# A change to a kernel

A Trainium2 kernel in Tile. Each change is traced through the code before it is run; then its result is given, and at the end why.

## The inputs

From the reference program:

~~~python
kernel_name = 'mk_gnn_resnorm_d2_gnn_r8_4a3870'
~~~

The reference program's inputs, by name, type and shape:

~~~text
x: float32 [12500, 64]
src: int32 [200000]
dst: int32 [200000]
edge_attr_32: float32 [200000, 32]
edge_type_8: int32 [200000]
L0_gnn_u: float32 [16, 32]
L0_gnn_W1: float32 [192, 64]
L0_gnn_b1: float32 [64]
L0_gnn_W2: float32 [160, 64]
L0_gnn_b2: float32 [64]
L1_gnn_fc_weight: float32 [8, 64, 64]
L1_gnn_attn_weight: float32 [8, 128, 1]
~~~

## The kernel

This version passes the check below.

~~~python
from contextlib import ExitStack
import concourse.bass as bass
import concourse.tile as tile
from concourse import mybir
from concourse._compat import with_exitstack
from concourse.bass import ds
from concourse.ap import dram_disjoint_views
from concourse.masks import make_identity
F32 = mybir.dt.float32
BF16 = mybir.dt.bfloat16
I32 = mybir.dt.int32
AF = mybir.ActivationFunctionType
OP = mybir.AluOpType
AX = mybir.AxisListType
ENG = mybir.EngineType
PSUM = bass.MemoryType.PSUM
N, E, D, DE, NR = 12500, 200000, 64, 32, 8
P = 125
EC = 128
NT = N // P
KS = 4
RE = KS * EC
S = 2
K = S * KS
RQ = 4
NCE = -(-E // EC)
NRE = -(-NCE // KS)
NRUN = -(-NRE // RQ) * RQ
NC = NRUN * KS
NG = -(-NRE // S)
W = 96
NWIN = (N + W - 1) // W
GX = 5
FIRST = 90
NSL = NG - FIRST
LAST = 6
NPT, JT, JQ = 5, 20, 4
NP = 128 * JT
MID = 3
NTAB = NPT * NP
NQ1 = 4
Q = 3 * NR + 1
C = D + 1
EPS = 1e-5
@with_exitstack
def gnn_kernel(ctx: ExitStack, tc, x, xT, xP, src, dstp, dst, et, eaT, u, W1, b1, W2, b2, fc, aw, out):
    nc = tc.nc
    consts = ctx.enter_context(tc.tile_pool(name="consts", bufs=1))
    keep = ctx.enter_context(tc.tile_pool(name="keep", bufs=1))
    dram = ctx.enter_context(tc.tile_pool(name="dram", bufs=1, space=bass.MemoryType.DRAM))
    fixed = ctx.enter_context(tc.tile_pool(name="fixed", bufs=1, space=PSUM))
    a_tab = dram.tile([NTAB, D], F32, name="a_tab")
    b_tab = dram.tile([NTAB, D], F32, name="b_tab")
    z_tab = dram.tile([N * NR, D + 1], F32, name="z_tab")
    d_tab = dram.tile([N + W, Q], BF16, name="d_tab")
    x1_tab = dram.tile([N, D], F32, name="x1_tab")
    bases = dram.tile([3, NRUN], F32, name="bases")
    rel_tab = dram.tile([NRUN, RE], BF16, name="rel_tab")
    views = {"z": z_tab, "d": d_tab, "x1": x1_tab, "out": out}
    views = {name: [*dram_disjoint_views(t[:, :], LAST), t[:, :]] for name, t in views.items()}
    def place(name, i=None):
        return views[name][max(-1, i - NG + LAST) if i is not None else -1]
    def gather(to, table, idx, chunks):
        for k in range(chunks):
            nc.gpsimd.indirect_dma_start(
                out=to[:, k, :], out_offset=None, in_=table[:, :],
                in_offset=bass.IndirectOffsetOnAxis(ap=idx[:, k:k + 1], axis=0))
        if chunks < to.shape[1]:
            nc.gpsimd.memset(to[:, chunks:, :], 0.0)
    nodes = ctx.enter_context(ExitStack())
    npool = nodes.enter_context(tc.tile_pool(name="nodes", bufs=1))
    xa = npool.tile([2 * D, NTAB], F32, name="xa")
    bpool = nodes.enter_context(tc.tile_pool(name="sources", bufs=12))
    def rows_of(table, idx, n, chunks):
        bg = bpool.tile([EC, n * KS, D], F32, name="bg")
        gather(bg, table, idx, chunks)
        return bg
    with (
        tc.tile_pool(name="pre", bufs=1) as pre,
        tc.tile_pool(name="pre_ps", bufs=1, space=PSUM) as pps,
        tc.manual_schedule(),
    ):
        NQ = NRUN // RQ
        part = [slice(k * NP, (k + 1) * NP) for k in range(NPT)]
        half = [slice(k * NP // 2, (k + 1) * NP // 2) for k in range(NPT)]
        src_h = keep.tile([EC, GX * K], I32, name="src_h")
        nc.sync.dma_start(src_h, src[:, :GX * K])
        w1x = consts.tile([2 * D, 2, D], F32, name="w1x")
        for h in range(2):
            nc.scalar.dma_start(w1x[h * D:(h + 1) * D], W1[0:2 * D, :].rearrange("(s i) o -> i s o", s=2))
        u0 = consts.tile([DE, 1], F32, name="u0")
        nc.scalar.dma_start(u0, u[0:1, :].rearrange("o c -> c o"))
        w1u = consts.tile([DE, D], F32, name="w1u")
        nc.scalar.dma_start(w1u, W1[2 * D + DE:, :])
        c1 = consts.tile([128, D], F32, name="c1")
        nc.scalar.dma_start(c1, b1.partition_broadcast(128))
        dg = pre.tile([NQ, RQ, RE], I32, name="dg")
        nc.sync.dma_start(dg, dst.rearrange("(q r) e -> q r e", r=RQ))
        for k in range(NPT):
            (nc.scalar if k == 0 or k % 2 else nc.sync).dma_start(xa[:, half[k]], xP[:, half[k]])
        w2u = consts.tile([DE, D], F32, name="w2u")
        nc.sync.dma_start(w2u, W2[2 * D:, :])
        c2 = consts.tile([P, D], F32, name="c2")
        nc.sync.dma_start(c2, b2.partition_broadcast(P))
        w1e = consts.tile([128, D], F32, name="w1e")
        nc.sync.dma_start(w1e[W:, :], W1[2 * D:2 * D + DE, :])
        dst_i = keep.tile([EC, NC], I32, name="dst_i")
        nc.sync.dma_start(dst_i, dstp)
        src_i = keep.tile([EC, NC], I32, name="src_i")
        nc.sync.dma_start(src_i, src)
        ident = consts.tile([128, 128], F32, name="ident")
        make_identity(nc, ident)
        none = consts.tile([128, 1], F32, name="none")
        nc.vector.memset(none, 0.0)
        iota = consts.tile([128, 128], F32, name="iota")
        nc.gpsimd.iota(iota, pattern=[[1, 128]], base=0, channel_multiplier=0,
                       allow_small_or_imprecise_dtypes=True)
        iota_p = consts.tile([128, 1], F32, name="iota_p")
        nc.gpsimd.iota(iota_p, pattern=[[0, 1]], base=0, channel_multiplier=1,
                       allow_small_or_imprecise_dtypes=True)
        steps = consts.tile([128, NWIN], F32, name="steps")
        nc.gpsimd.iota(steps, pattern=[[W, NWIN]], base=0, channel_multiplier=0,
                       allow_small_or_imprecise_dtypes=True)
        firsts = consts.tile([P, NT], F32, name="firsts")
        nc.gpsimd.iota(firsts, pattern=[[P, NT]], base=0, channel_multiplier=0,
                       allow_small_or_imprecise_dtypes=True)
        paces = consts.tile([1, NSL], F32, name="paces")
        nc.gpsimd.iota(paces, pattern=[[P, NSL]], base=0, channel_multiplier=0,
                       allow_small_or_imprecise_dtypes=True)
        own_rows = [rows_of(x, src_h[:, g * K:(g + 1) * K], S, K) for g in range(GX)]
        eps = consts.tile([P, 1], F32, name="eps")
        nc.vector.memset(eps, EPS)
        one_f = consts.tile([1, 1], F32, name="one_f")
        nc.vector.memset(one_f, 1.0)
        ones_row = consts.tile([1, W], BF16, name="ones_row")
        nc.vector.memset(ones_row, 1.0)
        dqs = []
        for j in range(2):
            t = keep.tile([P, Q], BF16, name=f"dq{j}")
            nc.vector.memset(t[:, 3 * NR:], 1.0)
            dqs.append(t)
        zero_q = pre.tile([W, Q], BF16, name="zero_q")
        nc.vector.memset(zero_q, 0.0)
        lo = [pre.tile([1, 2 * NG], F32, name=f"lo{i}") for i in range(2)]
        for t in lo:
            nc.vector.memset(t, float(N))
        up = [pre.tile([1, 2 * NSL], F32, name=f"up{i}") for i in range(2)]
        for t in up:
            nc.vector.memset(t, float(P))
        nc.sync.dma_start(d_tab[N:, :], zero_q)
        minus_p = consts.tile([128, 1], F32, name="minus_p")
        nc.vector.tensor_scalar_mul(minus_p, iota_p, -1.0)
        psc = fixed.tile([128, 512], F32, name="psc")
        nc.vector.tensor_copy(psc[:, :W], iota[:, :W])
        iota_n, iota_r = psc[:EC, :W], psc[:EC, :NR]
        def common(c, wu):
            n = c.shape[0]
            ps = pps.tile([128, D], F32, name="ps_c", tag="ps_ab0", bufs=3)
            nc.tensor.matmul(ps[:n], u0.to_broadcast([DE, n]), wu, start=True, stop=True)
            nc.vector.tensor_add(c, c, ps[:n])
        low = pre.tile([NQ, RQ], F32, name="low")
        nc.vector.tensor_reduce(low, dg, AX.X, OP.min)
        nc.sync.dma_start(bases[0].rearrange("(q r) -> q r", r=RQ), low)
        base_b = keep.tile([EC, NRUN], F32, name="base_b")
        nc.sync.dma_start(base_b, bases[0].partition_broadcast(EC))
        dr = pre.tile([NQ, RQ, RE], BF16, name="dr")
        nc.vector.tensor_sub(dr, dg, low.unsqueeze(2).to_broadcast([NQ, RQ, RE]))
        nc.sync.dma_start(rel_tab.rearrange("(q r) e -> q r e", r=RQ), dr)
        high = pre.tile([NQ, RQ], F32, name="high")
        nc.vector.tensor_reduce(high, dg, AX.X, OP.max)
        nc.vector.tensor_sub(high, high, low)
        past = pre.tile([NQ, RQ, NWIN], F32, name="past")
        nc.vector.tensor_tensor(past, steps[:NQ, None, :].to_broadcast([NQ, RQ, NWIN]),
                                high.unsqueeze(2).to_broadcast([NQ, RQ, NWIN]), OP.is_le)
        count = pre.tile([NQ, RQ], F32, name="count")
        nc.vector.tensor_reduce(count, past, AX.X, OP.add)
        nc.sync.dma_start(bases[1].rearrange("(q r) -> q r", r=RQ), count)
        begun = pre.tile([NQ, RQ, NT], F32, name="begun")
        nc.vector.tensor_tensor(begun, firsts[:NQ, None, :].to_broadcast([NQ, RQ, NT]),
                                low.unsqueeze(2).to_broadcast([NQ, RQ, NT]), OP.is_le)
        at = pre.tile([NQ, RQ], F32, name="at")
        nc.vector.tensor_reduce(at, begun, AX.X, OP.add)
        nc.vector.tensor_scalar(at, at, -1.0, float(P), OP.add, OP.mult)
        nc.sync.dma_start(bases[2].rearrange("(q r) -> q r", r=RQ), at)
        both = pre.tile([1, 3, NRUN], F32, name="both")
        nc.sync.dma_start(both, bases.rearrange("(o s) r -> o s r", o=1))
        common(c1, w1u)
        def tables(k):
            b_k = pre.tile([128, JT, D], F32, name="b_s", bufs=3)
            a_k = pre.tile([128, JT, D], F32, name="a_s", bufs=3)
            for i in range(0, JT // 2, JQ):
                n = min(JQ, JT // 2 - i)
                ps = [pps.tile([128, JQ, 2, D], F32, name=f"ps_ab{h}", bufs=3) for h in range(2)]
                for j in range(n):
                    at = k * NP // 2 + (i + j) * 128
                    for h in range(2):
                        rows = slice(h * D, (h + 1) * D)
                        nc.tensor.matmul(ps[h][:, j, :, :], xa[rows, at:at + 128], w1x[rows, :, :], start=True, stop=True)
                for h in range(2):
                    mine = slice(2 * i + h, 2 * (i + n), 2)
                    nc.scalar.copy(b_k[:, mine, :], ps[h][:, :n, 1, :])
                    nc.vector.tensor_add(a_k[:, mine, :], ps[h][:, :n, 0, :], c1[:, None, :].to_broadcast([128, n, D]))
            nc.scalar.dma_start(b_tab[part[k], :].rearrange("(p j) d -> p j d", j=JT), b_k)
            nc.sync.dma_start(a_tab[part[k], :].rearrange("(p j) d -> p j d", j=JT), a_k)
            nc.scalar.copy(xa[D:, half[k]], none[D:].to_broadcast([D, NP // 2]))
            nc.scalar.copy(xa[D:, half[NPT - 1].stop:][:, half[k]], none[D:].to_broadcast([D, NP // 2]))
        for k in range(MID):
            tables(k)
        aws = []
        for j in range(4):
            t = npool.tile([128, S, D], F32, name=f"aw{j}")
            nc.scalar.copy(t[W:, :, :], w1e[W:, None, :].to_broadcast([DE, S, D]))
            aws.append(t)
        et_i = keep.tile([EC, NC], I32, name="et_i")
        w2x = consts.tile([2 * D, D], F32, name="w2x")
        fcw = consts.tile([2 * D, NR, D], F32, name="fcw")
        wsd = consts.tile([D, 2, NR], F32, name="wsd")
        awb = consts.tile([D, 2, NR, D], F32, name="awb")
        loads = [(et_i, et), (w2x, W2[0:2 * D, :]), *((fcw[h * D:(h + 1) * D], fc.rearrange("r i o -> i r o")) for h in range(2))]
        loads += [(awb[:, s, :, :], aw[:, s * D:(s + 1) * D].partition_broadcast(D)) for s in range(2)]
        loads += [(xa[:D, p:p + 2500], xT[:, p:p + 2500]) for p in range(0, N, 2500)]
        rel = keep.tile([EC, NC], F32, name="rel")
        nc.vector.tensor_sub(
            rel.rearrange("p (r k) -> p r k", k=KS), dst_i.rearrange("p (r k) -> p r k", k=KS),
            base_b.unsqueeze(2).to_broadcast([EC, NRUN, KS]))
        row_i = keep.tile([EC, NC], I32, name="row_i")
        def later():
            nc.vector.scalar_tensor_tensor(row_i, src_i, float(NR), et_i, OP.mult, OP.add)
            for s in range(2):
                nc.vector.tensor_mul(awb[:, s, :, :], awb[:, s, :, :], fcw[:D])
                nc.vector.tensor_reduce(wsd[:, s, :], awb[:, s, :, :], AX.X, OP.add)
        base_row = keep.tile([1, NRUN], I32, name="base_row")
        count_row = keep.tile([1, NRUN], I32, name="count_row")
        rest = keep.tile([1, 1], I32, name="rest")
        slot_row = keep.tile([1, NSL], I32, name="slot_row")
        nc.vector.tensor_copy(base_row, both[:, 0, :])
        nc.vector.tensor_copy(count_row, both[:, 1, :])
        more = pre.tile([1, 1], F32, name="more")
        nc.vector.tensor_reduce(more, both[:, 1, :], AX.X, OP.max)
        one = pre.tile([1, 1], F32, name="one")
        nc.vector.tensor_scalar(one, more, 1.5, None, OP.is_lt)
        nc.vector.tensor_reduce(lo[0][:, :NG - 1], both[:, 2, S:].rearrange("o (g s) -> o g s", s=S), AX.X, OP.min)
        step = 1
        while step < NG:
            nc.vector.tensor_tensor(lo[1][:, :NG], lo[0][:, :NG], lo[0][:, step:step + NG], OP.min)
            lo.reverse()
            step *= 2
        nc.vector.scalar_tensor_tensor(up[0][:, NSL:], lo[0][:, FIRST:NG], one, paces, OP.mult, OP.subtract)
        step = 1
        while step < NSL:
            nc.vector.tensor_tensor(up[1][:, NSL:], up[0][:, NSL:], up[0][:, NSL - step:2 * NSL - step], OP.min)
            up.reverse()
            step *= 2
        done = pre.tile([1, NSL], F32, name="done")
        nc.vector.scalar_tensor_tensor(done, up[0][:, NSL:], float(P), paces, OP.min, OP.add)
        nc.vector.tensor_scalar(rest, done[:, NSL - 1:], float(N), None, OP.is_lt)
        nc.vector.tensor_scalar(slot_row, done, -float(P), 0.0, OP.add, OP.max)
        for k in range(MID, NPT):
            tables(k)
        common(c2, w2u)
    def window_of(row, at, *engines):
        return nc.values_load(row[0:1, at], engines=engines, min_val=0, max_val=N - 1,
                              skip_runtime_bounds_check_because="a destination, so a node")
    def values(row, engine, most):
        return list(nc.values_load_multi_w_load_instructions(
            row, engines=[engine], min_val=0, max_val=most,
            skip_runtime_bounds_check_because="each is of a node")[1])
    def any_left():
        return nc.values_load(rest[0:1, 0:1], min_val=0, max_val=1)
    def anew(edges, node):
        with tc.For_i(0, NRUN) as r:
            n = nc.values_load(count_row[0:1, ds(r, 1)], min_val=1, max_val=NWIN)
            with tc.For_i(0, n) as w:
                edges(r, w)
        with tc.For_i(0, N, P) as n0:
            node(nc.s_assert_within(n0, 0, N - P, skip_runtime_bounds_check_because="the first node of a tile"))
    def spread(psum, row, n):
        if row.shape[0] == W:
            return row
        ps = psum.tile([W, n, 512], F32, name="ps_row")
        for s in range(n):
            nc.tensor.matmul(ps[:, s, :RE], ones_row, row[:, s, :], start=True, stop=True)
        return ps[:, :, :RE]
    def choose(work, rel_of, n, bufs=2):
        oh = work.tile([EC, n * KS, W], F32, name="oh", bufs=bufs)
        nc.vector.tensor_tensor(oh, iota_n[:, None, :].to_broadcast([EC, n * KS, W]),
                                rel_of.unsqueeze(2).to_broadcast([EC, n * KS, W]), OP.is_equal)
        return oh
    def further(work, r, w):
        chunks = ds(r * KS, KS)
        idx = work.tile([EC, KS], I32, name="x_idx")
        nc.vector.tensor_copy(idx, src_i[:, chunks])
        rl = work.tile([EC, KS], F32, name="x_rel")
        nc.vector.tensor_scalar(rl, dst_i[:, chunks], base_b[:, ds(r, 1)], None, OP.subtract)
        nc.vector.tensor_scalar(rl, rl, steps[:, ds(w, 1)], None, OP.subtract)
        row_i = work.tile([1, RE], I32, name="x_row_i")
        nc.sync.dma_start(row_i, dst[ds(r, 1), :])
        nc.vector.tensor_scalar(row_i, row_i, base_b[0:1, ds(r, 1)], None, OP.subtract)
        row = work.tile([1, 1, RE], BF16, name="x_row")
        nc.vector.tensor_scalar(row[:, 0, :], row_i, steps[0:1, ds(w, 1)], None, OP.subtract)
        base = nc.s_assert_within(
            window_of(base_row, ds(r, 1), ENG.DVE, ENG.SP, ENG.Activation) + w * W, 0, N - 1,
            skip_runtime_bounds_check_because="the window holds a destination of the run")
        return idx, rl, row, base
    def sum0(work, psum, n, raw, bg_of, rel_of, row_of, ea_of, wins_of, aw_t, xa=xa):
        row = row_of()
        cb = work.tile([128, n, RE], F32, name="cb", bufs=4)
        nc.sync.dma_start(cb[W:, :, :], ea_of.rearrange("r c e -> c r e"))
        for s, b in enumerate(wins_of(ENG.SP)):
            nc.sync.dma_start(aw_t[:W, s, :], a_tab[ds(b, W), :])
        bg = bg_of()
        yield
        ps_row = spread(psum, row, n)
        if raw:
            bT = work.tile([D, n, RE], F32, name="bT", bufs=3)
            turned = psum.tile([D, n, KS, EC], F32, name="turned")
            for s in range(n):
                for i in range(KS):
                    nc.tensor.transpose(turned[:, s, i, :], bg[:, s * KS + i, :], ident)
                nc.scalar.copy(bT[:, s, :], turned[:, s, :, :].rearrange("d i e -> d (i e)"))
        yield
        nc.vector.tensor_scalar(cb[:W, :, :], ps_row, iota_p[:W], None, OP.is_equal)
        yield
        pm = psum.tile([EC, n * KS, D], F32, name="pm")
        for k in range(n * KS):
            s, i = divmod(k, KS)
            nc.tensor.matmul(pm[:, k, :], cb[:, s, i * EC:(i + 1) * EC], aw_t[:, s, :], start=True, stop=not raw)
            if raw:
                nc.tensor.matmul(pm[:, k, :], bT[:, s, i * EC:(i + 1) * EC], w1x[:D, 1, :], start=False, stop=True)
        oh = choose(work, rel_of, n)
        yield
        msg = work.tile([EC, n * KS, D], F32, name="msg")
        if raw:
            nc.scalar.activation(msg, pm, AF.Relu)
        else:
            nc.vector.tensor_add(msg, pm, bg)
            nc.scalar.activation(msg, msg, AF.Relu)
        yield
        pa = psum.tile([128, n, W], F32, name="pa")
        for k in range(n * KS):
            s, i = divmod(k, KS)
            nc.tensor.matmul(pa[D:, s, :], msg[:, k, :], oh[:, k, :], start=(i == 0), stop=(i == KS - 1))
        yield
        wins = wins_of(ENG.DVE)
        yield
        for s, b in enumerate(wins):
            mine = xa[D:, ds(b, W)]
            nc.vector.tensor_add(mine, mine, pa[D:, s, :])
    def parts(work, v, to, shape):
        rest = work.tile(shape, F32, name="rest")
        nc.vector.tensor_copy(to(0), v)
        nc.vector.tensor_sub(rest, v, to(0))
        nc.vector.tensor_copy(to(1), rest)
        nc.vector.tensor_sub(to(2), rest, to(1))
    def finish0(work, psum, n0_of, dq, xa=xa, i=None, bank="pz"):
        at = n0_of(ENG.SP)
        xn = work.tile([P, D], F32, name="xn", bufs=6)
        nc.sync.dma_start(xn, x[ds(at, P), :])
        yield
        n0 = n0_of(ENG.DVE)
        yield
        xs = work.tile([2 * D, P], F32, name="xs")
        nc.vector.tensor_copy(xs, xa[:, ds(n0, P)])
        yield
        po = psum.tile([P, D], F32, name="po")
        nc.tensor.matmul(po, xs, w2x, start=True, stop=True)
        yield
        y = work.tile([P, D], F32, name="y")
        nc.vector.tensor_add(y, po, c2)
        nc.vector.scalar_tensor_tensor(y, y, 0.0, xn, OP.max, OP.add)
        st = work.tile([P, nc.vector.BN_STATS_DIM], F32, name="ln_st")
        nc.vector.bn_stats(out=st, in_=y)
        mv = work.tile([P, nc.vector.BN_AGGR_DIM], F32, name="ln_mv")
        nc.vector.bn_aggr(out=mv, in_=st)
        v = work.tile([P, 1], F32, name="ln_v1")
        nc.scalar.activation(v, mv[:, 1:2], AF.Sqrt, bias=eps)
        yield
        nc.vector.reciprocal(v, v)
        x1 = work.tile([P, 2, D], F32, name="x1")
        nc.vector.tensor_scalar(x1, y[:, None, :].to_broadcast([P, 2, D]), mv[:, 0:1], v, OP.subtract, OP.mult)
        nc.sync.dma_start(place("x1", i)[ds(at, P), :], x1[:, 0, :])
        yield
        pz = psum.tile([128, 2, 512], F32, name=bank)
        px = pz[:, 1, 256:256 + P]
        nc.tensor.transpose(px, x1.rearrange("p h d -> p (h d)"), ident[:P, :P])
        yield
        x1T = work.tile([2 * D, P], F32, name="x1T")
        nc.vector.tensor_copy(x1T, px)
        yield
        for h in range(2):
            rows = slice(h * D, (h + 1) * D)
            nc.tensor.matmul(pz[:P, h, :256], x1T[rows], fcw[rows, h * NR // 2:(h + 1) * NR // 2, :], start=True, stop=True)
        yield
        pw = psum.tile([P, D], F32, name="pw")
        nc.tensor.matmul(pw[:, :2 * NR], x1T[:D], wsd.rearrange("d s r -> d (s r)"), start=True, stop=True)
        yield
        z = work.tile([P, NR, D + 1], F32, name="z", bufs=3)
        nc.scalar.copy(z[:, :, :D].rearrange("p (h r) d -> p h r d", h=2),
                       pz[:P, :, :256].rearrange("p h (r d) -> p h r d", d=D))
        nc.vector.tensor_copy(z[:, :, D], pw[:, :NR])
        nc.sync.dma_start(
            place("z", i)[ds(at * NR, P * NR), :].rearrange("(p r) c -> p (r c)", r=NR),
            z.rearrange("p r c -> p (r c)"))
        parts(work, pw[:, NR:2 * NR], lambda i: dq[:, i * NR:(i + 1) * NR], [P, NR])
        nc.sync.dma_start(place("d", i)[ds(at, P), :], dq)
    def slot(i):
        return lambda engine: nc.values_load(
            slot_row[0:1, i - FIRST:i - FIRST + 1], engines=[engine], min_val=0, max_val=N - P,
            skip_runtime_bounds_check_because="the first node of a tile")
    def span(g):
        n = min(S, NRE - g * S)
        return n, min(n * KS, NCE - g * K), slice(g * K, g * K + n * KS)
    def row_load(work, g):
        def load():
            n = span(g)[0]
            row = work.tile([W, n, RE], BF16, name="row", bufs=4)
            nc.sync.dma_start(row.rearrange("p s e -> p (s e)"),
                              rel_tab[g * S:g * S + n, :].rearrange("s e -> (s e)").partition_broadcast(W))
            return row
        return load
    def wins_load(g):
        return lambda engine: values(base_row[0:1, g * S:g * S + span(g)[0]], engine, N - 1)
    def all_of(pieces):
        for _ in pieces:
            pass
    class Banks:
        def __init__(self, pool, tags={}, **bufs):
            self.pool, self.tags, self.bufs = pool, tags, bufs
        def tile(self, shape, dt, name):
            return self.pool.tile(shape, dt, name=name, tag=self.tags.get(name, name), bufs=self.bufs.get(name, 1))
    groups, slots = {}, {}
    def group(g):
        if 0 <= g < NG:
            next(groups[g], None)
    def node(i):
        if i in slots:
            next(slots[i], None)
    def in_order(pieces):
        for piece in pieces.split():
            {"g": group, "n": node, "s": scaled}[piece[0]](NG + int(piece[1:]))
    def scaled(i):
        next(scales[i], None)
    with (
        tc.tile_pool(name="l0", bufs=2) as work,
        tc.tile_pool(name="l0_ps", bufs=1, space=PSUM) as pool,
        tc.manual_schedule(),
    ):
        psum = Banks(pool, {"po": "small", "pw": "small", "turned": "pz"})
        for i in range(-3, NG - 2):
            g = i + 3
            if g < NG:
                n, chunks, c = span(g)
                bg_of = (lambda g=g: own_rows[g]) if g < GX else (
                    lambda c=c, n=n, chunks=chunks: rows_of(b_tab, src_i[:, c], n, chunks))
                groups[g] = sum0(work, psum, n, g < GX, bg_of, rel[:, c], row_load(work, g),
                                 eaT[g * S:g * S + n], wins_load(g), aws[g % 4])
            if FIRST <= g < NG:
                slots[g] = finish0(work, psum, slot(g), dqs[g % 2], i=g, bank="ps_row" if g == NG - 1 else "pz")
            group(i + 3)
            if i >= 2 and loads:
                nc.scalar.dma_start(*loads.pop(0))
            if i == 20:
                later()
            node(i + 3)
            node(i - 2)
            group(i)
            node(i - 1)
            node(i - 2)
            group(i)
            group(i + 2)
            group(i)
            node(i)
            node(i - 1)
            node(i - 2)
            node(i - 1)
            group(i)
            node(i)
            node(i - 1)
            group(i + 3)
            group(i + 1)
            node(i)
        in_order("""
            n-4 n-3 n-3 g-2 g-1 g-2 g-2 n-4 g-1 g-2 n-1 n-2 n-2 n-4 g-1 g-1 g-1 n-2 n-1 n-3
            n-2 n-3 n-1 n-3 n-1 n-3 n-2 n-1 n-3 n-2 n-2 n-1 n-1 n-2 n-2 n-2 n-1 n-1 n-1""")
    nodes.close()
    def sums_of(pool):
        acc = pool.tile([C, N + W], F32, name="acc")
        top = pool.tile([C, N + W], F32, name="top")
        for t in (acc, top):
            nc.scalar.copy(t, none[:C].to_broadcast([C, N + W]))
        return acc, top
    sums = ctx.enter_context(ExitStack())
    acc, top = sums_of(sums.enter_context(tc.tile_pool(name="late", bufs=1)))
    def sum1(work, psum, n, chunks, idx, rel_of, et_of, row_of, wins_of, odd=0):
        row = row_of()
        dw = work.tile([W, n, Q], BF16, name="dw", bufs=4)
        for s, b in enumerate(wins_of(ENG.SP)):
            nc.sync.dma_start(dw[:, s, :], d_tab[ds(b, W), :])
        zg = work.tile([EC, n * KS, C], F32, name="zg", bufs=5)
        gather(zg, z_tab, idx, chunks)
        yield
        off = work.tile([W, n, RE], BF16, name="off")
        nc.scalar.activation(off, spread(psum, row, n), AF.Abs, bias=minus_p[:W])
        yield
        yield
        ohT = work.tile([W, n, RE], BF16, name="ohT", bufs=4)
        nc.scalar.activation(ohT, off, AF.Relu, bias=1.0, scale=-1.0)
        yield
        pq = psum.tile([EC, n * KS, Q], F32, name="pq")
        for k in range(n * KS):
            s, i = divmod(k, KS)
            nc.tensor.matmul(pq[:, k, :], ohT[:, s, i * EC:(i + 1) * EC], dw[:, s, :], start=True, stop=True)
        yield
        oh = choose(work, rel_of, n, bufs=3)
        yield
        er = work.tile([EC, n * KS, NR], F32, name="er")
        nc.vector.tensor_tensor(er, iota_r[:, None, :].to_broadcast([EC, n * KS, NR]),
                                et_of.unsqueeze(2).to_broadcast([EC, n * KS, NR]), OP.is_equal)
        ed = work.tile([EC, n * KS, 3, NR], F32, name="ed")
        nc.vector.tensor_tensor(ed, pq[:, :, :3 * NR].rearrange("p k (j r) -> p k j r", j=3),
                                er.unsqueeze(2).to_broadcast([EC, n * KS, 3, NR]), OP.mult)
        e = work.tile([EC, n * KS], F32, name="e")
        nc.vector.tensor_reduce(e, ed.rearrange("p k j r -> p k (j r)"), AX.X, OP.add)
        yield
        nc.vector.tensor_add(e, e, zg[:, :, D])
        score = psc[:EC, W + odd * K:W + odd * K + n * KS]
        nc.vector.scalar_tensor_tensor(score, e, 0.0, pq[:, :, 3 * NR], OP.max, OP.mult)
        half = KS // 2
        by_run, es = oh.rearrange("p (s i) w -> p s i w", s=n), score.rearrange("p (s i) -> p s i", s=n)
        oe = work.tile([EC, n, half, W], F32, name="oe")
        other = psc[:EC, 128:128 + n * half * W].rearrange("p (s i w) -> p s i w", s=n, i=half)
        for to, i in ((oe, slice(0, half)), (other, slice(half, KS))):
            nc.vector.tensor_mul(to, by_run[:, :, i, :], es[:, :, i].unsqueeze(3).to_broadcast([EC, n, half, W]))
        t = work.tile([EC, n, W], F32, name="t")
        nc.vector.tensor_max(other[:, :, 1, :], oe[:, :, 1, :], other[:, :, 1, :])
        nc.vector.tensor_max(t, oe[:, :, 0, :], other[:, :, 0, :])
        nc.vector.tensor_max(t, t, other[:, :, 1, :])
        yield
        pt = psum.tile([128, n * (EC + W)], F32, name="pt")
        tt = pt[:W, :n * EC].rearrange("p (s e) -> p s e", s=n)
        rows = pt[:C, n * EC:].rearrange("p (s w) -> p s w", s=n)
        for s in range(n):
            nc.tensor.transpose(tt[:, s, :], t[:, s, :], ident[:EC, :EC])
        yield
        wins, wins_a = wins_of(ENG.DVE), wins_of(ENG.Activation)
        yield
        m = work.tile([W, n], F32, name="m")
        nc.vector.tensor_reduce(m, tt, AX.X, OP.max)
        for s in range(n):
            nc.tensor.matmul(rows[:, s, :], m[:, s:s + 1].to_broadcast([W, C]), ident[:W, :W],
                             start=True, stop=True)
        yield
        most = work.tile([C, n, W], F32, name="most")
        d = work.tile([C, n, W], F32, name="d")
        for s in range(S):
            if s < n:
                nc.vector.tensor_max(most[:, s, :], top[:, ds(wins[s], W)], rows[:, s, :])
                nc.vector.tensor_sub(d[:, s, :], top[:, ds(wins[s], W)], most[:, s, :])
                nc.scalar.copy(top[:, ds(wins_a[s], W)], most[:, s, :])
            yield
        pb = psum.tile([128, 2 * n * W + n + 3 * n * KS], F32, name="pb")
        factor, sums = (pb[:C, j * n * W:(j + 1) * n * W].rearrange("c (s w) -> c s w", s=n) for j in range(2))
        column = pb[:W, 2 * n * W:2 * n * W + n]
        pm = pb[:, 2 * n * W + n:].rearrange("p (k j) -> p k j", j=3)
        for s in range(n):
            nc.tensor.matmul(column[:, s:s + 1], most[0:1, s, :], one_f, start=True, stop=True)
        yield
        mq = work.tile([W, n, 3], BF16, name="mq")
        parts(work, column, lambda i: mq[:, :, i], [W, n])
        yield
        for k in range(n * KS):
            s, i = divmod(k, KS)
            nc.tensor.matmul(pm[:, k, :], ohT[:, s, i * EC:(i + 1) * EC], mq[:, s, :], start=True, stop=True)
        yield
        em = work.tile([EC, n * KS], F32, name="em")
        nc.vector.tensor_reduce(em, pm, AX.X, OP.add)
        nc.vector.tensor_sub(em, score, em)
        nc.scalar.activation(factor, d, AF.Exp)
        wz = work.tile([EC, n * KS, C], F32, name="wz")
        nc.scalar.activation(wz[:, :, D], em, AF.Exp)
        for k in range(n * KS):
            nc.scalar.activation(wz[:, k, :D], zg[:, k, :D], AF.Copy, scale=wz[:, k, D:])
        yield
        for k in range(n * KS):
            s, i = divmod(k, KS)
            nc.tensor.matmul(sums[:, s, :], wz[:, k, :], oh[:, k, :], start=(i == 0), stop=(i == KS - 1))
        yield
        for s, b in enumerate(wins):
            mine = acc[:, ds(b, W)]
            nc.vector.tensor_mul(mine, mine, factor[:, s, :])
            nc.vector.tensor_add(mine, mine, sums[:, s, :])
    def finish1(work, psum, n0_of, y_of, tell=lambda n0: None):
        n0 = n0_of(ENG.SP)
        xn = work.tile([P, D], F32, name="xn1", bufs=5)
        nc.sync.dma_start(xn, x1_tab[ds(n0, P), :])
        tell(n0)
        yield
        n0 = n0_of(ENG.Activation)
        own = work.tile([C, P], F32, name="own")
        nc.scalar.copy(own, acc[:, ds(n0, P)])
        yield
        pl = psum.tile([P, C], F32, name="pl")
        nc.tensor.transpose(pl, own, ident[:C, :C])
        yield
        y, mv = y_of()
        den = work.tile([P, 1], F32, name="den")
        nc.vector.tensor_scalar_max(den, pl[:, D:], 1e-30)
        nc.vector.reciprocal(den, den)
        nc.vector.scalar_tensor_tensor(y, pl[:, :D], den, xn, OP.mult, OP.add)
        st = work.tile([P, nc.vector.BN_STATS_DIM], F32, name="ln_st")
        nc.vector.bn_stats(out=st, in_=y)
        nc.vector.bn_aggr(out=mv, in_=st)
    def scale1(work, n0s, y, mv, js=(None,), last=False):
        n = len(n0s)
        v = work.tile([P, n], F32, name="ln_v")
        nc.scalar.activation(v, mv[:, :n, 1], AF.Sqrt, bias=eps)
        if not last:
            back = work.tile([1, 1], F32, name="back")
            nc.scalar.activation(back, none[:1], AF.Exp)
        yield
        nc.vector.reciprocal(v, v)
        shift = work.tile([P, n], F32, name="ln_shift")
        nc.vector.scalar_tensor_tensor(shift, mv[:, :n, 0], -1.0, v, OP.mult, OP.mult)
        yield
        for j, (n0, i) in enumerate(zip(n0s, js)):
            nc.scalar.activation(y[:, j, :], y[:, j, :], AF.Identity, bias=shift[:, j:j + 1], scale=v[:, j:j + 1])
            nc.sync.dma_start(place("out", i)[ds(n0, P), :], y[:, j, :])
    with (
        tc.tile_pool(name="l1", bufs=2) as work,
        tc.tile_pool(name="l1_ps", bufs=1, space=PSUM) as pool,
        tc.manual_schedule(),
    ):
        psum = Banks(pool, pq=2, pb=2)
        groups, slots, ys, scales, places = {}, {}, {}, {}, {}
        def y_of(i):
            q, at = divmod(i - FIRST, NQ1)
            if at == 0:
                ys[q] = (work.tile([P, NQ1, D], F32, name="y1"),
                         work.tile([P, NQ1, nc.vector.BN_AGGR_DIM], F32, name="ln_mv"))
            return ys[q][0][:, at, :], ys[q][1][:, at, :]
        for i in range(-3, NG - 2):
            g = i + 3
            if g < NG:
                n, chunks, c = span(g)
                groups[g] = sum1(work, psum, n, chunks, row_i[:, c], rel[:, c], et_i[:, c],
                                 row_load(work, g), wins_load(g), g % 2)
            if i >= FIRST:
                slots[i] = finish1(work, psum, slot(i), lambda i=i: y_of(i), lambda n0, i=i: places.update({i: n0}))
            group(i + 3)
            node(i)
            group(i)
            group(i - 1)
            group(i + 2)
            group(i + 1)
            group(i + 2)
            node(i - 3)
            group(i)
            group(i)
            group(i + 2)
            group(i - 1)
            group(i - 1)
            group(i + 1)
            group(i)
            group(i)
            group(i - 1)
            group(i - 2)
            group(i - 1)
            group(i)
            node(i - 3)
            for q in scales:
                next(scales[q], None)
            group(i)
            node(i - 2)
            for q in scales:
                next(scales[q], None)
            q, at = divmod(i - 3 - FIRST, NQ1)
            if i - 3 >= FIRST and at == NQ1 - 1:
                js = range(i - 3 - at, i - 2)
                scales = {q: scale1(work, [places[j] for j in js], *ys[q], js)}
                next(scales[q])
        some = any_left()
        for i in (NG - 2, NG - 1):
            slots[i] = finish1(work, psum, slot(i), lambda i=i: y_of(i), lambda n0, i=i: places.update({i: n0}))
        q = (NSL - 1) // NQ1
        first = FIRST + q * NQ1
        def batch(q, js):
            yield from scale1(work, [places[j] for j in js], *ys[q], js, last=True)
        scales = {NG: batch(q - 1, range(first - NQ1, first)), NG + 1: batch(q, range(first, NG))}
        in_order("""
            g-3 g-2 g-3 g-2 g-1 g-3 g-3 g-1 g-2 g-2 g-2 g-4 g-2 g-1 n-2 g-2 g-3 g-1 g-2 g-2 n-5 g-1 g-2 g-1
            g-1 n-4 n-5 g-2 n-4 g-1 g-3 n-4 g-1 g-1 n-3 g-1 g-2 g-1 g-2 n-2 g-1 n-3 n-3 n-1 s0 n-2 n-2 g-1
            g-1 n-1 n-1 s0 s0 n-1 s1 s1 s1""")
    sums.close()
    with tc.For_i(0, some):
        with (
            tc.tile_pool(name="r0", bufs=1) as work,
            tc.tile_pool(name="r0_ps", bufs=1, space=PSUM) as psum,
        ):
            xr = work.tile([2 * D, N + W], F32, name="xr")
            nc.sync.dma_start(xr[:D, :N], xT)
            nc.scalar.copy(xr[D:, :], none[D:].to_broadcast([D, N + W]))
            awr = work.tile([128, 1, D], F32, name="awr")
            nc.scalar.copy(awr[W:, 0, :], w1e[W:, :])
            def edges0(r, w):
                idx, rl, row, base = further(work, r, w)
                bg = work.tile([EC, KS, D], F32, name="bg")
                def bg_of():
                    gather(bg, b_tab, idx, KS)
                    return bg
                all_of(sum0(work, psum, 1, False, bg_of, rl, lambda: row, eaT[ds(r, 1)], lambda engine: [base],
                            awr, xr))
            anew(edges0, lambda at: all_of(finish0(work, psum, lambda engine: at, dqs[0], xr)))
        with (
            tc.tile_pool(name="r1", bufs=1) as work,
            tc.tile_pool(name="r1_ps", bufs=1, space=PSUM) as psum,
        ):
            acc, top = sums_of(work)
            def edges1(r, w):
                idx, rl, row, base = further(work, r, w)
                chunks = ds(r * KS, KS)
                etx = work.tile([EC, KS], I32, name="x_et")
                nc.vector.tensor_copy(etx, et_i[:, chunks])
                nc.vector.tensor_copy(idx, row_i[:, chunks])
                all_of(sum1(work, psum, 1, KS, idx, rl, etx, lambda: row, lambda engine: [base]))
            def node1(at):
                y = work.tile([P, 1, D], F32, name="y1")
                mv = work.tile([P, 1, nc.vector.BN_AGGR_DIM], F32, name="ln_mv")
                all_of(finish1(work, psum, lambda engine: at, lambda: (y[:, 0, :], mv[:, 0, :])))
                all_of(scale1(work, [at], y, mv))
            anew(edges1, node1)
def kernel(x, src, dst, edge_attr_32, edge_type_8, L0_gnn_u, L0_gnn_W1, L0_gnn_b1, L0_gnn_W2,
           L0_gnn_b2, L1_gnn_fc_weight, L1_gnn_attn_weight):
    import numpy as np
    import concourse.bacc as bacc
    from concourse.bass_utils import run_bass_kernel_spmd
    x, src, dst, ea, et = (np.asarray(a) for a in (x, src, dst, edge_attr_32, edge_type_8))
    more = NC * EC - E
    srcp, etp, dstp, dstr = (np.pad(a, (0, more), mode="edge") for a in (src, et, dst, dst))
    dstp[E:] = 1 << 20
    by_chunk = [a.reshape(NC, EC).T for a in (srcp, dstp, etp)]
    eap = np.pad(ea, ((0, more), (0, 0)))
    given = {
        "x": x,
        "xT": x.T,
        "xP": np.pad(x, ((0, NTAB - N), (0, 0))).reshape(NPT, 128, JT // 2, 2, D).transpose(3, 4, 0, 2, 1).reshape(
            2 * D, NTAB // 2),
        "src": by_chunk[0],
        "dstp": by_chunk[1],
        "dst": dstr.reshape(NRUN, RE),
        "et": by_chunk[2],
        "eaT": eap.reshape(NRUN, RE, DE).transpose(0, 2, 1),
        "u": L0_gnn_u,
        "W1": L0_gnn_W1,
        "b1": L0_gnn_b1,
        "W2": L0_gnn_W2,
        "b2": L0_gnn_b2,
        "fc": L1_gnn_fc_weight,
        "aw": np.asarray(L1_gnn_attn_weight)[:, :, 0],
    }
    nc = bacc.Bacc("TRN2", target_bir_lowering=False, num_devices=1)
    arrays, args = {}, []
    for name, a in given.items():
        a = np.ascontiguousarray(a)
        arrays[f"in_{name}"] = a
        args.append(nc.dram_tensor(f"in_{name}", a.shape, mybir.dt.from_np(a.dtype), kind="ExternalInput").ap())
    args.append(nc.dram_tensor("out", (N, D), F32, kind="ExternalOutput").ap())
    with tile.TileContext(nc) as tc:
        gnn_kernel(tc, *args)
    r = run_bass_kernel_spmd(nc, [arrays], core_ids=[0])
    return r.results[0]["out"]
~~~

## The check

Each version is built for the chip and then run in the instruction-level simulator with its race detector on. The run must end, and the outputs must be finite and agree with the reference within bounds. A version can fail by a data race, a semaphore race, a deadlock, NaN or inf, wrong values, a read of memory that it has not written, or a refusal by the build. The simulator fills memory that was never written with NaN and refuses most reads of bytes that still belong to an earlier tile. Tile gives a tile its slot at its first write; tiles of one tag take their slots in the order in which the code first writes them, while other ready work may be reordered; a deadlock over slots is found when the kernel is built.

## Change 1, to the kernel above

~~~diff
--- before.py
+++ after.py
@@ -630,7 +630,7 @@
         tc.tile_pool(name="l1_ps", bufs=1, space=PSUM) as pool,
         tc.manual_schedule(),
     ):
-        psum = Banks(pool, pq=2, pb=2)
+        psum = Banks(pool, pq=2, pb=3)
         groups, slots, ys, scales, places = {}, {}, {}, {}, {}
         def y_of(i):
             q, at = divmod(i - FIRST, NQ1)
@@ -647,13 +647,13 @@
             if i >= FIRST:
                 slots[i] = finish1(work, psum, slot(i), lambda i=i: y_of(i), lambda n0, i=i: places.update({i: n0}))
             group(i + 3)
-            node(i)
+            node(i - 1)
             group(i)
             group(i - 1)
             group(i + 2)
             group(i + 1)
             group(i + 2)
-            node(i - 3)
+            node(i - 4)
             group(i)
             group(i)
             group(i + 2)
@@ -663,21 +663,23 @@
             group(i)
             group(i)
             group(i - 1)
+            group(i - 3)
             group(i - 2)
-            group(i - 1)
+            group(i)
+            node(i - 4)
+            for q in scales:
+                next(scales[q], None)
             group(i)
             node(i - 3)
             for q in scales:
                 next(scales[q], None)
-            group(i)
-            node(i - 2)
-            for q in scales:
-                next(scales[q], None)
-            q, at = divmod(i - 3 - FIRST, NQ1)
-            if i - 3 >= FIRST and at == NQ1 - 1:
-                js = range(i - 3 - at, i - 2)
+            q, at = divmod(i - 4 - FIRST, NQ1)
+            if i - 4 >= FIRST and at == NQ1 - 1:
+                js = range(i - 4 - at, i - 3)
                 scales = {q: scale1(work, [places[j] for j in js], *ys[q], js)}
                 next(scales[q])
+        for q in scales:
+            all_of(scales[q])
         some = any_left()
         for i in (NG - 2, NG - 1):
             slots[i] = finish1(work, psum, slot(i), lambda i=i: y_of(i), lambda n0, i=i: places.update({i: n0}))
@@ -687,7 +689,7 @@
             yield from scale1(work, [places[j] for j in js], *ys[q], js, last=True)
         scales = {NG: batch(q - 1, range(first - NQ1, first)), NG + 1: batch(q, range(first, NG))}
         in_order("""
-            g-3 g-2 g-3 g-2 g-1 g-3 g-3 g-1 g-2 g-2 g-2 g-4 g-2 g-1 n-2 g-2 g-3 g-1 g-2 g-2 n-5 g-1 g-2 g-1
+            n-3 n-6 g-5 g-4 n-6 n-5 g-3 g-2 g-3 g-2 g-1 g-3 g-3 g-1 g-2 g-2 g-2 g-4 g-2 g-1 n-2 g-2 g-3 g-1 g-2 g-2 n-5 g-1 g-2 g-1
             g-1 n-4 n-5 g-2 n-4 g-1 g-3 n-4 g-1 g-1 n-3 g-1 g-2 g-1 g-2 n-2 g-1 n-3 n-3 n-1 s0 n-2 n-2 g-1
             g-1 n-1 n-1 s0 s0 n-1 s1 s1 s1""")
     sums.close()
~~~

### Trace

**1. The diff, hunk by hunk.**
- `pb=2` becomes `pb=3`: one more PSUM buffer for tag `pb` in `l1_ps`.
- `node(i)` becomes `node(i - 1)`, and the first `node(i - 3)` becomes `node(i - 4)`: `finish1` runs one trip later. This touches `xn1`, `own`, `pl`, `y1`, `ln_mv`.
- One `group(i - 1)` is removed and `group(i - 3)` is added before `group(i - 2)`. The tail calls are rearranged. This touches every `sum1` tile that lives late: `pb` with its slice `factor`, `oh`, `wz`; and the register values `wins`.
- The quad test uses `i - 4`. Leftover `scales` are drained after the loop.
- The `in_order` string gains `n-3 n-6 g-5 g-4 n-6 n-5` at its front.

**2. Constants.** NCE = 1563, NRE = 391, NRUN = 392, NG = 196, NSL = 106, so the loop runs i = -3..193.

**3. PSUM for `pb=3`.** `pb` is `[128, 2*2*96 + 2 + 24]` = 410 fp32, 1640 B, one bank. `pq` is 200 fp32, one bank, twice. `pt` is 448 fp32, one bank. `pl` takes one. `psc` in `fixed` takes one. `spread` returns the row at once, because `row.shape[0] == W`, so no `ps_row` is made. The sum is 3 + 2 + 1 + 1 + 1 = 8 banks, exactly the eight that the Trainium skill gives per partition. It fits.

**4. Pieces of `sum1`.** Counted by yields: 1 loads and gather; 2 `off`; 3 empty; 4 `ohT`; 5 `pq`; 6 `oh`; 7 `er`/`ed`/`e`; 8 `score`/`oe`/`t`; 9 transposes; 10 `wins`; 11 `m` and `rows`; 12 and 13 `most`/`d`/`top`; 14 `pb` column; 15 `mq`; 16 `pm`; 17 `em`/`wz`; 18 `sums` matmuls; 19 `acc`. That makes 19 pieces.
The new trip calls offsets +3, +2, +1, 0, -1, -2, -3 for 1, 3, 2, 7, 4, 1, 1 pieces, also 19. Group g therefore runs 14–17 in trip g+1, 18 in trip g+2, and 19 in trip g+3. Formerly 14–18 ran in g+1 and 19 in g+2.

**5. Does `pb` have enough slots?** `pb` of g is first written at piece 14 in trip g+1 and last read at piece 19 in trip g+3. Groups g+1 and g+2 take theirs in trips g+2 and g+3, and g+3 takes one in trip g+4, after the release. Three slots suffice.

**6. Other tiles whose lives grow.** `wz` (2 slots): written in trip g+1, last read at piece 18 in trip g+2. Group g+2 writes its own at piece 17 in trip g+3, after that read. `zg`, `ohT`, `dw`, `d`, `most`, `mq` and `score` are last used by piece 17 at unchanged places. That leaves `oh`, which piece 18 reads: `nc.tensor.matmul(sums[:, s, :], wz[:, k, :], oh[:, k, :], ...)`.

**7. `oh` slots by hand.** `oh = choose(work, rel_of, n, bufs=3)`, and the diff does not change it.
Trip -1: oh(0) takes slot 0. Trip 0: oh(1) takes slot 1. Trip 1: oh(2) takes slot 2. Trip 2: oh(3) needs slot 0, at the second `group(i + 1)`.
Before the change, group 0's piece 18 ran in trip 1, so slot 0 was free by then. Now piece 18 of group 0 is the `group(i - 2)` of trip 2. Is that before or after the second `group(i + 1)`?
Trip 2 in order: group 5 piece 1; group 2 piece 7; group 1 piece 14; group 4 piece 2; group 3 piece 5; group 4 piece 3; group 2 pieces 8, 9; group 4 piece 4; group 1 pieces 15, 16; **group 3 piece 6 (writes oh(3))**; group 2 pieces 10, 11; group 1 piece 17; `group(i - 3)`, which is -1 and does nothing; **group 0 piece 18 (last read of oh(0))**. The write is issued first, so four slots would be needed and there are three.

**8. Does this only delay, or does it close a cycle?** The write of oh(3) is `nc.vector.tensor_tensor(oh, ...)` on VectorE. It waits for the release of slot 0, after group 0's piece 18 on TensorE. Between them stands group 2's piece 11: `nc.vector.tensor_reduce(m, tt, AX.X, OP.max)`, then `nc.tensor.matmul(rows[:, s, :], m[:, s:s + 1].to_broadcast([W, C]), ...)`.
On VectorE, `m` comes behind the write of oh(3). The Trainium skill states that VectorE's queue is strict FIFO, so `m` cannot start. On TensorE the `rows` matmul waits on `m`, and group 0's `sums` matmuls come behind it. The skill says matmuls start and complete in program order; only weight loads are pulled ahead.
The ring is oh(3) → `sums` of group 0 → `rows` of group 2 → `m` of group 2 → oh(3).

**9. Could the scheduler move `m` or `sums` ahead?** Other ready work may be reordered in general, which would break the ring. This loop is inside `tc.manual_schedule()`, and the hand-interleaved calls make sense only if each engine keeps the written order. The body of `manual_schedule` is not printed; its name and use point to code order. The ring then recurs in every later trip of the main loop, starting at i = 2.

**10. Nodes.** `finish1` has 4 pieces: in trip j+1 the load, in j+3 `own`, in j+4 `pl` and `y`. `own` in trip j+3 follows group j's piece 19 through `group(i - 3)`, so `acc` is complete for that slot. `xn1` has 5 slots and lives through 4 trips. `places` is filled before `scale1` uses it.

**11. The tail.** After i = 193: group 191 has done 18 pieces, 192 has done 17, 193 has done 13, 194 has done 6, 195 has done 4. The prefix `g-5 g-4` gives 19 for 191 and 18 for 192, and the old `g-4` finishes 192. Group 195's `oh` follows 192's piece 18, so the tail itself has no slot trouble. Node 193 gets its load from `n-3`; 190 gets pieces 3 and 4 from `n-6 n-6`, and 191 gets piece 2 after `g-5`. The quad ending at 189 starts at i = 193 and is drained by `all_of`. Counts agree.

**12. Weighing.** PSUM fits exactly, and the node order and tail counts hold. The fault met first is in `oh`: its life grew by a trip while `bufs=3` stayed, and the needed release stands behind work that itself waits on the blocked VectorE write. The forecast is a deadlock over slots, reported when the kernel is built. The remaining doubt is whether the scheduler may hoist `m` past the blocked write.

Verdict before the run: it deadlocks (chance of passing: 9 in 100).

### Result

The version deadlocked.

~~~text
DeadlockException: Deadlock detected!
Tile dw_18991 (needed by I-18997, InstDMACopy from kernel.py::498) is waiting for a slot of tag 'dw' (without tag= or offset=, a tile's tag is its name) of pool 'l1' (bufs=4); all of that tag's slots are held by dw_18475, dw_18596, dw_18725, dw_18858.
Tile zg_18733 (needed by I-18736, InstDMACopy from kernel.py::65) is waiting for a slot of tag 'zg' (without tag= or offset=, a tile's tag is its name) of pool 'l1' (bufs=5); all of that tag's slots are held by zg_18304, zg_18343, zg_18393, zg_18483, zg_18604.
Tile oh_18677 (needed by I-18678, InstTensorTensor from kernel.py::286) is waiting for a slot of tag 'oh' (without tag= or offset=, a tile's tag is its name) of pool 'l1' (bufs=3); all of that tag's slots are held by oh_18381, oh_18449, oh_18556.
If the tiles on a line above must be live at the same time, raise bufs= for their tag or give some of them another tag.
  line 769, in kernel: with tile.TileContext(nc) as tc:
~~~

## Trying a fix

Steps 7 and 8 found this. `oh_18677` is group 3's; `oh_18381`, `oh_18449` and `oh_18556` are groups 0, 1 and 2, filling bufs=3. The `zg` and `dw` waits follow. Group i-2's piece 18 must precede group i+1's `choose`; moving it needs no further SBUF.

~~~diff
--- before.py
+++ after.py
@@ -660,4 +660,5 @@
             group(i - 1)
             group(i - 1)
+            group(i - 2)
             group(i + 1)
             group(i)
@@ -665,5 +666,4 @@
             group(i - 1)
             group(i - 3)
-            group(i - 2)
             group(i)
             node(i - 4)
~~~

Group g's last read of `oh` now stands in trip g+2 before group g+3 writes its own, so three slots suffice. Its `wz` comes from the trip before, and `pb` still frees in trip g+3 before the write in g+4. Piece counts per trip and the tail string stay as they were. The remaining risk is the longer life of the DVE window registers, or a later fault that the deadlock hid. Chance of passing: 88 in 100.

The patched version passed the check.

The run confirms that with piece 18 ahead of the second `group(i + 1)`, three `oh` slots suffice in the simulator; the patched version was not run on a chip. The patch cures the fault for the check and keeps the one-trip delay, giving up only part of its distance within the trip. The cause's "must precede" is stricter than the rule: by step 8 it would also do to issue piece 18 after the write but ahead of group i's piece 11, and a fourth `oh` slot is another place to mend. The first of these was not run. No hunk was tested alone.

## Why change 1 failed

The deciding rule is that a tile's slot is freed only after every access to it, and when all of a tag's slots are held, the next first write of that tag waits for this. That is how Tile releases tiles. The Trainium skill's PSUM page gives VectorE a strict FIFO queue and keeps matmuls in program order. Before the change, `sums` of group g ran in trip g+1, a trip before group g+3 wrote its `oh`.

On a chip. The build stops while the instructions are being ordered, so no program exists and nothing reaches a chip.

The trace in hindsight. Steps 7 and 8 decided it and hold. Step 9 rested on the unprinted body of `manual_schedule`; the deadlock settles that doubt for this version, since `m` was not hoisted past the blocked write. The pass of the patched version bears out steps 3, 5, 10 and 11 taken together: `pb=3`, the node order and the tail build and run in the simulator. Step 6 cleared `zg`, and its clearing of `dw` holds too; both appear in the message only as tiles held up behind `oh`.

To carry over. When a hand-ordered software pipeline moves a late stage by a trip, recount the slots of every tile that stage reads, not only the one whose `bufs` was raised. In the trip where a slot is reused, check that its last read is issued before the new write, or that nothing ahead of that read waits on the blocked engine.
